# A change to a kernel

A Trainium2 kernel in raw Bass. Each change is traced through the code before it is run; then its result is given, and at the end why.

## The inputs

From the reference program:

~~~python
kernel_name = 'mk_dlrm_tower_d1_rec_r8_4526d2'
~~~

The reference program's inputs, by name, type and shape:

~~~text
dense_ctx: float32 [512, 16]
ids: int32 [512, 32]
tbl_0: float32 [1250, 32]
tbl_1: float32 [1250, 32]
tbl_2: float32 [1250, 32]
tbl_3: float32 [125000, 32]
tbl_4: float32 [12500, 32]
tbl_5: float32 [1250, 32]
tbl_6: float32 [1000, 32]
tbl_7: float32 [12500, 32]
tbl_8: float32 [1250, 32]
tbl_9: float32 [1000, 32]
tbl_10: float32 [1250, 32]
tbl_11: float32 [125000, 32]
tbl_12: float32 [125000, 32]
tbl_13: float32 [1250, 32]
tbl_14: float32 [1250, 32]
tbl_15: float32 [1000, 32]
tbl_16: float32 [125000, 32]
tbl_17: float32 [125000, 32]
tbl_18: float32 [1250, 32]
tbl_19: float32 [1000, 32]
tbl_20: float32 [1250, 32]
tbl_21: float32 [1000, 32]
tbl_22: float32 [1000, 32]
tbl_23: float32 [12500, 32]
tbl_24: float32 [125000, 32]
tbl_25: float32 [1250, 32]
tbl_26: float32 [12500, 32]
tbl_27: float32 [1250, 32]
tbl_28: float32 [125000, 32]
tbl_29: float32 [1000, 32]
tbl_30: float32 [1000, 32]
tbl_31: float32 [1250, 32]
W_top1: float32 [272, 512]
b_top1: float32 [512]
W_top2: float32 [512, 256]
b_top2: float32 [256]
W_top3: float32 [256, 1]
L0_rec_filter_0: float32 [1, 1024, 128]
L0_rec_filter_1: float32 [1, 4096, 128]
~~~

## The kernel

This version passes the check below. Parts that the changes do not touch are left out, as marked.

~~~python
import concourse.bass as bass
from concourse import mybir
from contextlib import ExitStack
P = 128
BATCH, FIELDS, COLS, FEATS = 512, 32, 32, 128
BT = BATCH // P
J = 4
UPT = COLS // J
UNITS = BT * UPT
W = J * P
REP = P // FIELDS
CHUNKS = (FIELDS // 2) // REP
LAST = CHUNKS
PARTS = [(0, 2), (2, CHUNKS), (LAST, LAST + 1)]
NP = len(PARTS)
PRODUCTS = [(0, 1), (1, 2), (2, CHUNKS), (LAST, LAST + 1)]
NPR = len(PRODUCTS)
PARTED = 2
# ... lines 19 to 28 left out
HB = 4
SPT = FIELDS // HB
STEPS = J * SPT
SUMS = 2
YB = 6
TR = 2 * J
OWNERS = ["SVSVSVSV", "SVSVSVSV"]
# ... lines 36 to 42 stand in the diff
AT_UPPER, AT_LOWER, AT_PART_F0 = [6, 5], 7, [3, 5]
AT_HI5, AT_LO5, AT_HI, AT_LO, AT_Z1 = 13, 15, 22, 24, 25
AT_TRANSPOSE, AT_EVACUATE, AT_COPY = 18, 19, 0
# ... lines 46 to 51 stand in the diff
MAC0, SCALED0, SUMS0, FINISHED0 = YB * HB, YB * SUMS, TR, 1
def steps_of(who, q):
    if q < 0:
        return -sum(OWNER[i % STEPS] == who for i in range(q + 1, 0))
# ... lines 56 to 69 left out
def tower(nc, ids, tables, w1a, w1b, w1s, f1, eye, dense_t, wt1, bt1, wt2, bt2, wt3, out):
# ... lines 71 to 75 left out
    with ctx:
        def sb(name, shape, dt=f32):
            return ctx.enter_context(nc.sbuf_tensor(name, shape, dt))
        def sem(name):
            return ctx.enter_context(nc.semaphore(name))
        ids_all = sb("ids_all", [P, BT, FIELDS], i32)
        rows_tiles = [sb(f"rows{t}", [P, FIELDS, COLS]) for t in range(2)]
        rows = rows_tiles[0]
        x_tiles = [sb(f"x{t}", [P, UPT, J, FIELDS]) for t in range(2)]
        ident = sb("ident", [P, P])
        xt = sb("xt", [P, P])
        xt_dram = nc.dram_tensor("xt_dram", (2 * FIELDS, J, P), f32, kind="Internal").ap()
# ... lines 88 to 94 left out
        zq_hi = [sb(f"zq_hi{c}", [P, W], f32r) for c in range(PARTED)]
        zq_lo = [sb(f"zq_lo{c}", [P, W], f32r) for c in range(PARTED)]
        f0q_hi = sb("f0q_hi", [P, PARTED, FEATS], f32r)
        f0q_lo = sb("f0q_lo", [P, PARTED, FEATS], f32r)
        f1_hi = sb("f1_hi", [P, FIELDS * FEATS], f32r)
        f1_lo = sb("f1_lo", [P, FIELDS * FEATS], f32r)
        cur_hi = sb("cur_hi", [P, 2, W], f32r)
        cur_lo = sb("cur_lo", [P, 2, W], f32r)
        scaled = sb("scaled", [P, TR, ROWS, FEATS])
        sums = sb("sums", [P, 2, J, FEATS])
        scratch = scaled[:, :, :, :].rearrange("p t r n -> p (t r n)")
        f1_raw = scratch[:, 0:FIELDS * FEATS]
        fa, fb = [scratch[:, (FIELDS + o * CHUNKS) * FEATS:(FIELDS + (o + 1) * CHUNKS) * FEATS]
                  .rearrange("p (c n) -> p c n", n=FEATS) for o in range(2)]
        raw_end = (FIELDS + 2 * CHUNKS) * FEATS
        first = raw_end
        x_twice = scratch[:, first:first + J * 2 * FIELDS].rearrange("p (j f) -> p j f", j=J)
        twice_eye = scratch[0:2 * FIELDS, first + J * 2 * FIELDS:first + J * 2 * FIELDS + 2 * FIELDS]
# ... lines 113 to 119 stand in the diff
        for per, fields in PICKS:
            size = len(fields) * per * COLS
            small.append(scratch[0:PV, picks_at:picks_at + size])
            picks_at += size
        n_picked = len(PICKED_FIELDS)
        second = 3 * len(PICKS[1][1]) * PICKS[1][0] * COLS // 2
        homes = [b_flat, scratch[:, picks_at:], z[:, :, :].rearrange("p c n -> p (c n)"), scratch[:, picks_at + second:]]
        ids_h = rows_tiles[1][:, :, :].rearrange("p h d -> p (h d)").bitcast(f16).rearrange("p (g n) -> p g n", n=W)
        for (per, fields), home in zip(PICKS, homes):
            size = 3 * len(fields) * per * COLS
            pieces.append(home[0:PV, 0:size // 2].bitcast(bf16).rearrange("p (r s d) -> p r s d", s=3, d=COLS))
        one_hot = scratch[:, TR * ROWS * FEATS - RING * W // 2:].bitcast(bf16).rearrange("p (r n) -> p r n", r=RING)
        diag = f1_lo[:, 0:n_picked * P].rearrange("p (i b) -> p i b", b=P)
        low_at = (CHUNKS + 1) * W - 2 * n_picked * COLS
        low = b_flat[:, low_at:low_at + n_picked * COLS].rearrange("p (i d) -> p i d", d=COLS)
        low_word = b_flat[:, low_at + n_picked * COLS:].bitcast(i32).rearrange("p (i d) -> p i d", d=COLS)
        ids_f = sb("ids_f", [P, FIELDS])
        ones = sb("ones", [P, P], f32r)
        row_of = sb("row_of", [P, sum(sorted({per for per, _ in PICKS}))], i32)
        row_of_f = sb("row_of_f", [P, sum(sorted({per for per, _ in PICKS}))])
# ... lines 140 to 160 stand in the diff
        y_flat = [y[:, :, :].rearrange("p h n -> p (h n)") for y in y_ps]
        order = [(UPT * STEPS - YB + k) % YB for k in range(YB)]
        h1_ps, h2_ps = [[y_flat[bank] for bank in banks]
                        for banks in (order[:MLP1 // P], order[MLP1 // P:])]
# ... lines 165 to 168 left out
        mlp_in = sem("mlp_in")
        dense_cleared = sem("dense_cleared")
        dense_in = sem("dense_in")
# ... lines 172 to 190 left out
        permuted = sem("permuted")
# ... lines 192 to 206 left out
        xt_ready = sem("xt_ready")
        xt_stored = sem("xt_stored")
        a_loaded = sem("a_loaded")
        b_loaded = [sem(f"b{part}_loaded") for part in range(NP)]
        products = sem("products")
        zq_hi_done = [sem(f"zq_hi{c}_done") for c in range(PARTED)]
        zq_lo_done = [sem(f"zq_lo{c}_done") for c in range(PARTED)]
# ... lines 214 to 221 left out
        z1_reduced = sem("z1_reduced")
# ... lines 223 to 226 left out
        sums_done = sem("sums_done")
        last_sum_done = sem("last_sum_done")
        finished = sem("finished")
# ... lines 230 to 236 stand in the diff
        row_ready = sem("row_ready")
        row_copied = sem("row_copied")
        out_stored = sem("out_stored")
        block = ctx.enter_context(nc.Block())
        def batch_tiles(engine, body):
            for t in range(BT):
                body(t, t == BT - 1)
        ids_ps = [y_flat[g][:, 0:len(fields) * P] for g, (_, fields) in enumerate(PICKS)]
        picked_ps = [(y_flat[4:] + [cur_ps, a_ps])[g][:, 0:len(fields) * 3 * COLS].rearrange("p (i s d) -> p i s d", s=3, d=COLS)
                     for g, (_, fields) in enumerate(PICKS)]
# ... lines 247 to 267 left out
        def _(sp):
            sp.dma_start(ids_all[:, :, :], ids.rearrange("(t p) f -> p t f", p=P)).then_inc(ids_in, 16)
            sp.dma_start(ident[:, :], eye).then_inc(eye_in, 16)
# ... lines 271 to 274 left out
            sp.dma_start(fa[:, :, :], w1a).then_inc(f0_in, 16)
            sp.dma_start(fb[:, :, :], w1b).then_inc(f0_in, 16)
            sp.dma_start(f0s[:, :], w1s).then_inc(f0_in, 16)
            for half in range(2):
                part = slice(half * FIELDS // 2, (half + 1) * FIELDS // 2)
                if half == 1:
                    sp.wait_ge(gathered, 16 * len(FIRST_GATHERS))
                sp.dma_start(f1_raw.rearrange("m (h n) -> m h n", n=FEATS)[:, part, :],
                             f1.rearrange("(h m) n -> m h n", m=FEATS)[:, part, :]).then_inc(f1_in[half], 16)
            def spread(unit, first=False):
                here, stored, copied, made, loads_done = [v if first else sp.to_reg(v) for v in (
                    unit, unit * 32, unit - 1, unit * NPR, unit * (16 * REP) - 16 * REP)]
                if not first:
                    sp.wait_ge(a_loaded, loads_done)
                    for part in range(NP):
                        sp.wait_ge(b_loaded[part], loads_done)
                sp.wait_ge(xt_ready, here)
                for half in range(2):
                    dst = xt_dram[half * FIELDS:(half + 1) * FIELDS, :, :]
                    sp.dma_start(bass.AP(dst.tensor, dst.offset, [[P, J], [W, FIELDS], [1, P]]),
                                 xt[:, :]).then_inc(xt_stored, 16)
                sp.wait_ge(xt_stored, stored)
                if not first:
                    sp.wait_ge(a_copied, copied)
                for g in range(REP):
                    src = xt_dram[0:FIELDS, :, :]
                    sp.dma_start(a_rows[g * FIELDS:(g + 1) * FIELDS, :],
                                 bass.AP(src.tensor, src.offset, [[W, FIELDS], [1, W]])).then_inc(a_loaded, 16)
                if not first:
                    sp.wait_ge(products, made)
                for part, (lo_c, hi_c) in enumerate(PARTS):
                    for g in range(REP):
                        group = slice(g * FIELDS, (g + 1) * FIELDS)
                        from_row = FIELDS // 2 if lo_c == LAST else REP * lo_c + g
                        src = xt_dram[from_row:from_row + FIELDS, :, :]
# ... lines 310 to 328 stand in the diff
        def _(pool):
            def gather(h, t):
                pool.indirect_dma_start(
                    out=rows_tiles[t % 2][:, h, :], out_offset=None, in_=tables[h],
                    in_offset=bass.IndirectOffsetOnAxis(ap=ids_all[:, t, h:h + 1], axis=0)).then_inc(gathered, 16)
            at = 0
            for per in sorted({per for per, _ in PICKS}):
                nc.gpsimd.iota(row_of[:, at:at + per], [[1, per]], base=0, channel_multiplier=per).then_inc(rows_counted, 1)
                at += per
# ... lines 338 to 340 left out
            nc.gpsimd.memset(sums[:, 1, :, :], 0.0).then_inc(sums_done, SUMS0)
# ... lines 342 to 344 left out
            def lower_part(unit):
                pool.wait_ge(zq_hi_done[0], unit)
                nc.gpsimd.tensor_tensor(zq_lo[0][:, :], z[:, 0, :], zq_hi[0][:, :].bitcast(f32),
                                        ALU.subtract).then_inc(zq_lo_done[0], 1)
            def add_up(unit, u, pair, tiles=2):
# ... lines 350 to 355 left out
                for n, half in TREES[pair]:
                    nc.gpsimd.tensor_tensor(t[:, :, 0:half, :], t[:, :, 0:half, :], t[:, :, n - half:n, :],
                                            ALU.add).then_inc(pool_chain, 1)
# ... lines 359 to 364 left out
                nc.gpsimd.tensor_tensor(sums[:, u % 2, 2 * pair:2 * pair + tiles, :], t[:, :, 0, :], t[:, :, 1, :],
                                        ALU.add).then_inc(sums_done, tiles)
            lower_part(1)
            def body(t, last):
                per_unit = GATHERS_FIRST if t == 0 else GATHERS
                h = GATHERS_AHEAD if t == 0 else sum(sum(n) for n in GATHERS[EARLY:])
                for u in range(UPT):
                    unit = t * UPT + u
                    if u == EARLY:
                        h = 0
# ... lines 375 to 380 stand in the diff
                                gather(h, to)
                                h += 1
            batch_tiles(pool, body)
        @block.tensor
        def _(pe):
            def transpose(unit, dg, need):
                pe.wait_ge(permuted, need)
                pe.wait_ge(products, unit * NPR)
                pe.wait_ge(hi5_done, unit)
                pe.wait_ge(lo5_done, unit)
                nc.tensor.transpose(a_ps[:, 0:P], x_tiles[unit // UPT % 2][:, dg, :, :], ident[:, :]).then_inc(transposed, 1)
            def layer1(unit, c):
# ... lines 393 to 405 left out
                elif c < LAST:
                    part = [lo_c <= c < hi_c for lo_c, hi_c in PRODUCTS].index(True)
                    pe.wait_ge(products, unit * NPR + part + 1)
                    nc.tensor.matmul(cur_ps[:, :], f0[:, c, :], z[:, c, :],
                                     start=False, stop=False)
                else:
                    pe.wait_ge(lo5_done, unit + 1)
                    nc.tensor.matmul(cur_ps[:, :], f0p[:, :], zp[:, :], start=False, stop=True).then_inc(cur_done, 1)
# ... lines 414 to 420 left out
            for n, (g, k) in enumerate(PICK_STEPS):
# ... lines 422 to 426 left out
                for i in range(len(fields)):
                    last = nc.tensor.matmul(picked_ps[g][:, i, :, :].rearrange("p s d -> p (s d)"),
# ... lines 429 to 440 left out
            for j in range(J):
                last = nc.tensor.transpose(x_ps[0:2 * FIELDS, j * P:(j + 1) * P], x_twice[:, j, :], ident[:, :])
            last.then_inc(first_transposed, 1)
# ... lines 444 to 452 left out
            pe.wait_ge(permuted, 1)
            nc.tensor.transpose(x_ps[:, 0:P], x_tiles[0][:, 1, :, :], ident[:, :]).then_inc(first_xt, 1)
            pe.wait_ge(f0_folded, 2)
            pe.wait_ge(f0_parted, 3)
            for c in (0, 1, 2, LAST, 3):
# ... lines 458 to 465 left out
                last = nc.tensor.matmul(cur_ps[:, :], f0[:, c, :], z[:, c, :], start=(c == 0), stop=(c == 3))
            last.then_inc(cur_done, 1)
            pe.wait_ge(xt_ready, 1)
            pe.wait_ge(f1_split, 1)
            def body(t, last):
                for u in range(UPT):
                    unit = t * UPT + u
                    look, look2 = not (last and u == UPT - 1), not (last and u >= UPT - 2)
                    for q in range(STEPS):
                        j, c = q // SPT, q % SPT
# ... lines 476 to 481 stand in the diff
                            transpose(unit + 2, dg, 2 * ((unit + 2) // UPT) + (3 if first_part else 4))
                        if unit == 0 and q == 0:
                            pe.wait_ge(first_hi, 1)
# ... lines 485 to 489 left out
                        if OWNER[before % STEPS] == "V":
                            pe.wait_ge(macs, t * (UPT * MACS_PU) + (MAC0 + HB * steps_of("V", before)))
                        else:
                            pe.wait_ge(scaled_done, t * (UPT * SCALED_PU) + (SCALED0 + SUMS * steps_of("S", before)))
                        bank = y_flat[step % YB]
                        cols = slice(c * W, (c + 1) * W)
                        hi = cur_hi[:, u % 2, j * P:(j + 1) * P]
                        lo = cur_lo[:, u % 2, j * P:(j + 1) * P]
                        nc.tensor.matmul(bank, hi, f1_hi[:, cols], start=True, stop=False)
                        nc.tensor.matmul(bank, hi, f1_lo[:, cols], start=False, stop=False)
                        if unit == 0 and q == 0:
                            pe.wait_ge(first_lo, 1)
                        elif q == (SPT if unit == 0 else 0):
# ... lines 503 to 551 stand in the diff
                act.wait_ge(transposed, unit - 1)
                act.wait_ge(xt_stored, unit * 32 - 32)
                nc.scalar.copy(xt[:, :], a_ps[:, 0:P]).then_inc(xt_ready, 1)
            def copy_a(unit):
                act.wait_ge(a_loaded, unit * (16 * REP))
                nc.scalar.copy(a_ps[:, :], a_rows[:, :]).then_inc(a_copied, 1)
            def upper_part(unit, c):
                act.wait_ge(products, unit * NPR + c + 1)
                act.wait_ge(cur_done, unit)
                nc.scalar.copy(zq_hi[c][:, :], z[:, 0, :] if c == 0 else cur_ps[:, :]).then_inc(zq_hi_done[c], 1)
            def hi5(unit):
                act.wait_ge(products, unit * NPR + NPR if unit else 3)
                nc.scalar.copy(zp[:, :], a_ps[:, :]).then_inc(hi5_done, 1)
            def hi(unit, parity):
                act.wait_ge(cur_done, unit + 1)
                nc.scalar.activation(cur_hi[:, parity, :], cur_ps[:, :], ACT.Relu).then_inc(hi_done, 1)
            def permute(a, b, t=0):
                nc.scalar.copy(x_tiles[t % 2][:, a:b, :, :].rearrange("p g j h -> p (g j) h"),
                               rows_tiles[t % 2][:, :, a * J:b * J].rearrange("p h d -> p d h")).then_inc(permuted, 1)
            def copy_low(g):
                act.wait_ge(picked, steps_to[g])
# ... lines 573 to 579 stand in the diff
                load_small(act, g, i)
            act.preload_act_table(ACT.Relu)
            act.sem_inc(scaled_done, SCALED0)
            act.wait_ge(rows_counted, len({per for per, _ in PICKS}))
            nc.scalar.copy(row_of_f[:, :], row_of[:, :]).then_inc(picks_ready, 1)
            act.wait_ge(ids_in, 16)
            nc.scalar.copy(ids_f[:, :], ids_all[:, 0, :]).then_inc(picks_ready, 1)
            act.wait_ge(eye_in, 16)
            act.wait_ge(picks_ready, 2)
            for i in range(n_picked // 2):
                h = PICKED_FIELDS[i]
                nc.scalar.mul(diag[:, i, :], ident[:, :], ids_f[:, h:h + 1]).then_inc(diag_done[0], 1)
            def halve_ids(g):
                size = len(PICKS[g][1]) * P
                act.wait_ge(ids_spread, g + 1)
                nc.scalar.copy(ids_h[0:PV, g, 0:size], ids_ps[g][0:PV, 0:size]).then_inc(ids_halved, 1)
            for g in range(len(PICKS)):
                halve_ids(g)
                act.wait_ge(small_in[g], 2 * 16 * len(PICKS[g][1]))
                for piece in CUT_BY["act"][g]:
                    cut_piece(nc.scalar.copy, g, piece).then_inc(cut["act"], 1)
                if g > 0:
                    copy_low(g - 1)
            for r in range(2):
                part = slice(r * FIELDS, (r + 1) * FIELDS)
                src = ident[part, part]
                src = bass.AP(src.tensor, src.offset, [list(src.ap[0]), [0, 2], [1, FIELDS]])
                nc.scalar.copy(twice_eye[part, :].rearrange("p (h i) -> p h i", h=2), src).then_inc(eye_doubled, 1)
            act.wait_ge(eye_doubled, 2)
            row = list(twice_eye.ap[0])
            src = bass.AP(twice_eye.tensor, twice_eye.offset, [row, [FIELDS // 2, 2], [0, REP], [1, FIELDS]])
            nc.scalar.copy(turns[0:2 * FIELDS, 0:2, :].rearrange("p k (g i) -> p k g i", g=REP), src).then_inc(turns_done, 1)
            src = bass.AP(twice_eye.tensor, twice_eye.offset, [row, [REP, CHUNKS], [1, REP], [1, FIELDS]])
            nc.scalar.copy(turns[0:2 * FIELDS, 2:, :].rearrange("p k (g i) -> p k g i", g=REP), src).then_inc(turns_done, 1)
            def upper_of_f1(r):
                act.wait_ge(f1_in[r * 2 // QUARTERS], 16)
                nc.scalar.copy(f1_hi[:, quarter(r)], f1_raw[:, quarter(r)]).then_inc(f1_hi_done, 1)
# ... lines 617 to 625 left out
            nc.scalar.copy(x_first[0:2 * FIELDS, :], x_ps[0:2 * FIELDS, :]).then_inc(x_hi_done, 1)
            permute(1, 2)
            act.wait_ge(first_turned, 1)
            nc.scalar.copy(a_first[:, :], a_ps[:, :]).then_inc(first_a, 1)
            act.wait_ge(first_xt, 1)
            nc.scalar.copy(xt[:, :], x_ps[:, 0:P]).then_inc(xt_ready, 1)
# ... lines 632 to 635 left out
            nc.scalar.activation(cur_hi[:, 0, 0:P], cur_ps[:, 0:P], ACT.Relu).then_inc(first_hi, 1)
            upper_of_f1(3)
            act.wait_ge(first_lo, 1)
            nc.scalar.activation(cur_hi[:, 0, P:W], cur_ps[:, P:W], ACT.Relu).then_inc(hi_done, 1)
            permute(2, EARLY)
            def body(t, last):
                for u in range(UPT):
                    unit = t * UPT + u
                    look, look2 = not (last and u == UPT - 1), not (last and u >= UPT - 2)
                    for q in range(STEPS):
                        j, c = q // SPT, q % SPT
                        step = u * STEPS + q
                        if u == EARLY and not last and q in AT_PERMUTE:
                            half = AT_PERMUTE.index(q)
                            act.wait_ge(gathered, (t + 1) * (16 * FIELDS) + 16 * len(FIRST_GATHERS))
                            act.wait_ge(macs, t * UPT * MACS_PU + MAC0)
                            act.wait_ge(scaled_done, t * UPT * SCALED_PU + SCALED0)
                            permute(half * UPT // 2, (half + 1) * UPT // 2, t + 1)
                        if unit == 0 and q == AT_PERMUTE[0]:
                            permute(EARLY, UPT)
                        if look and q == AT_COPY:
                            copy_a(unit + 1)
                        if look2 and q == AT_EVACUATE:
                            evacuate(unit + 2)
                        if look and q in AT_UPPER:
# ... lines 661 to 667 stand in the diff
                        if OWNER[q] != "S":
                            continue
                        if c == 0:
                            act.wait_ge(sums_done, unit * J + (j + 1))
                        act.wait_ge(y_ready, t * (UPT * STEPS) + (step + 1))
                        row = HB * OWNER[j * SPT:q].count("S")
                        for r in range(HB):
                            h = c * HB + r
                            mul = nc.scalar.mul(scaled[:, (u % 2) * J + j, row + r, :],
                                                y_ps[step % YB][:, r, :], x_tiles[t % 2][:, u, j, h:h + 1])
# ... lines 678 to 695 stand in the diff
                n = 16 * REP
                lo_c, hi_c = PRODUCTS[part]
                load = [a <= lo_c < b for a, b in PARTS].index(True)
                dve.wait_ge(b_loaded[load], unit * n)
                dve.wait_ge(a_copied, unit)
                if lo_c == 1:
                    dve.wait_ge(z1_added, unit)
                    nc.vector.tensor_tensor(cur_ps[:, :], a_ps[:, :], b_rows[:, 1, :], ALU.mult).then_inc(products, 1)
                elif lo_c == LAST:
                    nc.vector.tensor_tensor(a_ps[:, :], a_ps[:, :], b_rows[:, LAST, :], ALU.mult).then_inc(products, 1)
# ... lines 706 to 710 left out
            def first_product(c):
                dve.wait_ge(first_a, 1)
                dve.wait_ge(first_turned, FIRST_ORDER.index(c) + 2)
                dst = a_ps[:, :] if c == LAST else z[:, c, :]
                made = nc.vector.tensor_tensor(dst, y_flat[c], a_first[:, :], ALU.mult)
                made.then_inc(products if c != 2 else first_third, 1)
            def first_lower(cols, done, hi_ready):
                dve.wait_ge(hi_ready, 1)
                nc.vector.scalar_tensor_tensor(cur_lo[:, 0, cols], cur_ps[:, cols], 0.0,
                                               cur_hi[:, 0, cols].bitcast(f32), ALU.max,
                                               ALU.subtract).then_inc(done, 1)
            def lower_part(unit):
                dve.wait_ge(zq_hi_done[1], unit)
                nc.vector.tensor_tensor(zq_lo[1][:, :], cur_ps[:, :], zq_hi[1][:, :].bitcast(f32),
                                        ALU.subtract).then_inc(zq_lo_done[1], 1)
            def lo5(unit):
                half = slice(P // 2, P)
                dve.wait_ge(hi5_done, unit + 1)
                nc.vector.tensor_tensor(zp[half, :], a_ps[half, :], zp[half, :].bitcast(f32),
                                        ALU.subtract).then_inc(lo5_done, 1)
            def lo(unit, parity):
                dve.wait_ge(hi_done, unit + 1)
                nc.vector.scalar_tensor_tensor(cur_lo[:, parity, :], cur_ps[:, :], 0.0,
                                               cur_hi[:, parity, :].bitcast(f32), ALU.max,
                                               ALU.subtract).then_inc(lo_done, 1)
            def rest_of_dense(n):
                p_, raw, start, width = ((dense_p, dense_raw, 2 * FIELDS, 2 * FIELDS),
                                         (wt1_dp, wt1_d_raw, FIELDS, FIELDS),
                                         (wt1_dp, wt1_d_raw, 3 * FIELDS, FIELDS))[n]
                dve.wait_ge(dense_parted, 2)
                part = slice(start, start + width)
                nc.vector.tensor_tensor(p_[part, :], raw[part, :], p_[part, :].bitcast(f32),
                                        ALU.subtract).then_inc(dense_parted, 1)
            def add_z1(unit, u, t):
                flat = z1[:, :, :].rearrange("p j b -> p (j b)")
                if u == 0:
                    nc.vector.tensor_scalar(flat, cur_ps[:, :], 0.0, None, ALU.max).then_inc(z1_added, 1)
                else:
                    dve.wait_ge(z1_added, unit)
                    nc.vector.scalar_tensor_tensor(flat, cur_ps[:, :], 0.0, flat, ALU.max, ALU.add).then_inc(z1_added, 1)
                if u == UPT - 1:
                    dve.wait_ge(z1_added, unit + 1)
                    nc.vector.tensor_reduce(z1_all[:, bass.ts(t, P)], z1[:, :, :].rearrange("p j b -> p b j"),
                                            AX.X, ALU.add).then_inc(z1_reduced, 1)
            def finish(unit, parity, u, final=False):
                dve.wait_ge(sums_done, (unit + 1) * J + SUMS0 - (1 if final else 0))
# ... lines 757 to 760 left out
                else:
                    dve.wait_ge(finished, (unit + 1) + FINISHED0)
                    nc.vector.scalar_tensor_tensor(z2[:, :, :], sums[:, parity, :, :], 0.0, z2[:, :, :],
                                                   ALU.max, ALU.add).then_inc(finished, 1)
            def reduce_z2(unit, slot):
# ... lines 766 to 773 stand in the diff
            nc.vector.tensor_scalar(ones[:, :], ident[:, :], 0.0, 1.0, ALU.mult, ALU.add).then_inc(ones_done, 1)
            dve.wait_ge(picks_ready, 2)
            for i in range(n_picked // 2, n_picked):
                h = PICKED_FIELDS[i]
                nc.vector.tensor_scalar(diag[:, i, :], ident[:, :], ids_f[:, h:h + 1], None,
                                        ALU.mult).then_inc(diag_done[1], 1)
            dve.wait_ge(finished, FINISHED0)
            unused = slice(2 * FIELDS, P)
# ... lines 782 to 785 left out
            def join(g):
                mine = slice(first_of[g], first_of[g] + len(PICKS[g][1]))
                dve.wait_ge(low_copied, g + 1)
                nc.vector.scalar_tensor_tensor(low_word[:, mine, :], picked_ps[g][:, :, 1, :], 256.0, low[:, mine, :],
                                               ALU.mult, ALU.add).then_inc(low_joined, 1)
                dve.wait_ge(low_joined, g + 1)
                for i, h in enumerate(PICKS[g][1]):
                    done = nc.vector.tensor_tensor(rows[:, h, :].bitcast(i32), picked_ps[g][:, i, 0, :].bitcast(i32),
                                                   low_word[:, first_of[g] + i, :], ALU.bitwise_or)
                done.then_inc(joined, 1)
            widths = sorted({per for per, _ in PICKS})
            for n, (g, k) in enumerate(PICK_STEPS):
                per, fields = PICKS[g]
                size = len(fields) * P
                row = sum(w for w in widths if w < per) + k
# ... lines 801 to 807 left out
                nc.vector.tensor_scalar(one_hot[0:PV, n % RING, 0:size], ids_h[0:PV, g, 0:size],
                                        row_of_f[0:PV, row:row + 1], None, ALU.is_equal).then_inc(one_hot_done, 1)
# ... lines 810 to 823 left out
            for r in (1, 3):
                part = slice(r * FIELDS, (r + 1) * FIELDS)
                nc.vector.tensor_tensor(f0p[part, :], f0s[part, :], f0p[part, :].bitcast(f32),
                                        ALU.subtract).then_inc(f0_parted, 1)
            lower = slice(FIELDS, 2 * FIELDS)
            dve.wait_ge(x_hi_done, 1)
            nc.vector.tensor_tensor(x_first[lower, :], x_ps[lower, :], x_first[lower, :].bitcast(f32),
                                    ALU.subtract).then_inc(x_lo_done, 1)
# ... lines 832 to 841 left out
            def body(t, last):
                for u in range(UPT):
                    unit = t * UPT + u
                    look = not (last and u == UPT - 1)
                    for q in range(STEPS):
# ... lines 847 to 852 left out
                        if look and q in AT_PRODUCT:
                            product(unit + 1, AT_PRODUCT.index(q))
# ... lines 855 to 859 left out
                            dve.wait_ge(f0_folded, 2)
                            nc.vector.tensor_copy(f0q_hi[:, :, :], f0[:, 0:PARTED, :]).then_inc(f0q_hi_done, 1)
                        if unit == 0 and q == AT_PART_F0[1]:
# ... lines 863 to 870 stand in the diff
                            add_z1(unit + 1, (u + 1) % UPT, t)
                        if OWNER[q] != "V":
                            continue
                        start = "V" not in OWNER[j * SPT:q]
                        if start:
                            dve.wait_ge(scaled_done, t * (UPT * SCALED_PU)
                                        + (SCALED0 + SUMS * steps_of("S", u * STEPS + j * SPT - 1) + 1))
                        dve.wait_ge(y_ready, t * (UPT * STEPS) + (step + 1))
                        for r in range(HB):
                            h = c * HB + r
                            a = scaled[:, (u % 2) * J + j, r % SUMS, :]
                            if not (start and r < SUMS):
                                dve.wait_ge(macs, t * (UPT * MACS_PU)
                                            + (MAC0 + HB * steps_of("V", step - 1) + r - SUMS + 1))
                            nc.vector.scalar_tensor_tensor(a, y_ps[step % YB][:, r, :], x_tiles[t % 2][:, u, j, h:h + 1], a,
                                                           ALU.mult, ALU.add).then_inc(macs, 1)
            batch_tiles(dve, body)
            dve.wait_ge(scaled_done, SCALED0 + UNITS * SCALED_PU)
            dve.wait_ge(macs, MAC0 + UNITS * MACS_PU)
            last_rows = scaled[:, TR - 1, :, :].rearrange("p r n -> p n r")
            nc.vector.tensor_reduce(sums[:, (UNITS - 1) % 2, J - 1, :], last_rows, AX.X,
# ... lines 892 to 897 stand in the diff
    from concourse import mybir as _mybir
    from concourse.bass_utils import run_bass_kernel_spmd as _run
    nc = _bacc.Bacc("TRN2", target_bir_lowering=False, num_devices=1)
# ... lines 901 to 906 left out
    s = REP * _np.arange(CHUNKS)[None, :, None] + _np.arange(REP)[:, None, None]
# ... lines 908 to 931 left out
~~~

## The check

Each version is built for the chip and then run in the instruction-level simulator with its race detector on. The run must end, and the outputs must be finite and agree with the reference within bounds. A version can fail by a data race, a semaphore race, a deadlock, NaN or inf, wrong values, a read of memory that it has not written, or a refusal by the build. The simulator fills memory that was never written with NaN and refuses most reads of bytes that still belong to an earlier tile.

## Change 1, to the kernel above

~~~diff
--- before.py
+++ after.py
@@ -36,7 +36,7 @@
 OWNER = "".join(OWNERS[j // 2] for j in range(J))
 ROWS = max(o.count("S") for o in OWNERS) * HB
 MLP1, MLP2, DENSE = 512, 256, 16
-Z2_PARTS = [(0, BT - 1), (BT - 1, BT)]
+AHEAD = (BT - 1) * P
 AT_PERMUTE = [8, 14]
 AT_PRODUCT = [2, 4, 9, 11]
 AT_LAYER1 = {13: 1, 14: 2, 16: 3, 17: 0, 20: LAST}
@@ -46,6 +46,10 @@
 AT_FINISH = 30
 AT_DENSE, AT_DENSE_REST = 24, 27
 EARLY = UPT - 2
+DENSE_FROM, WEIGHTS_FROM = UNITS - 5, UNITS - 4
+AT_WT2, AT_WT1 = (UNITS - 5, (5, 20)), (UNITS - 4, (5, 20))
+AT_DENSE_UNIT = UNITS - 5
+AT_Z1_HI, AT_Z1_LO, AT_Z2T, AT_Z2T_HI, AT_Z2T_LO = 4, 8, 6, 12, 16
 GATHERS = [(2, 4), (2, 2), (2, 2), (2, 2), (2, 2), (2, 0), (2, 2), (2, 2)]
 GATHERS_AHEAD = 10
 GATHERS_FIRST = [(2, 2), (2, 2), (2, 2), (2, 2), (2, 2), (2, 0), (2, 2), (2, 2)]
@@ -113,7 +117,6 @@
         turns_at = FIELDS * FEATS - (CHUNKS + 2) * P
         turns = f1_lo[:, turns_at:FIELDS * FEATS].rearrange("p (k m) -> p k m", m=P)
         x_first = cur_hi[:, 1, :]
-        a_first = sb("a_first", [P, W])
         picks_at = first + J * 2 * FIELDS + 2 * FIELDS
         small, pieces = [], []
         b_flat = b_rows[:, :, :].rearrange("p c n -> p (c n)")
@@ -140,21 +143,29 @@
         z1 = sb("z1", [P, J, P])
         z2 = sb("z2", [P, J, FEATS])
         z1_all = sb("z1_all", [P, BT * P])
+        a_first = z1_all
         z2_all = sb("z2_all", [P, BT + 1, FEATS])
-        z2_t = sb("z2_t", [P, BATCH])
-        dense_raw = sb("dense_raw", [P, BATCH])[:, :]
-        wt1_d_raw = sb("wt1_d_raw", [P, MLP1])[:, :]
+        z2_t = sb("z2_t", [P, P])
+        dense_raw, wt1_d_raw = [x_tiles[0][:, :, :, :].rearrange("p g j h -> p (g j h)")[:, i * W:(i + 1) * W] for i in range(2)]
         dense_p = sb("dense_p", [P, BATCH], f32r)
         wt1_dp = sb("wt1_dp", [P, MLP1], f32r)
-        wt1_sb = sb("wt1_sb", [P, 2, MLP1])
-        wt2_sb = sb("wt2_sb", [P, MLP1 // P, MLP2])
+        wt2_hi = sb("wt2_hi", [P, MLP1 // P, MLP2], f32r)
+        wt2_lo = sb("wt2_lo", [P, MLP1 // P, MLP2], f32r)
+        wt1_hi = sb("wt1_hi", [P, 2, MLP1], f32r)
+        wt1_lo = [sb(f"wt1_lo{k}", [P, MLP1], f32r) for k in range(2)]
+        wt1_raw = rows_tiles[0][:, :, :].rearrange("p (k h) d -> p k (h d)", k=2)
+        wt2_raw = rows_tiles[1][:, :, :].rearrange("p (k h) d -> p k (h d)", k=MLP1 // P)
+        z1_hi, z1_lo = cur_hi[:, 0, :], cur_lo[:, 0, :]
+        z2t_hi, z2t_lo = [part[:, 0:AHEAD] for part in (zq_hi[0], zq_lo[0])]
         wt3_sb = sb("wt3_sb", [P, MLP2 // P])
-        bt1_sb = sb("bt1_sb", [P, MLP1 // P])
         bt2_sb = sb("bt2_sb", [P, MLP2 // P])
-        h1_size, h2_size = MLP1 // P * BATCH, MLP2 // P * BATCH
-        h1 = scratch[:, 0:h1_size].rearrange("p (k b) -> p k b", b=BATCH)
-        h2 = scratch[:, h1_size:h1_size + h2_size].rearrange("p (k b) -> p k b", b=BATCH)
-        y_row = scratch[0:1, h1_size + h2_size:h1_size + h2_size + BATCH]
+        h1_hi, h1_lo = [part[:, 0:MLP1 // P * AHEAD].rearrange("p (k b) -> p k b", b=AHEAD) for part in (f1_hi, f1_lo)]
+        at, late = 0, []
+        for blocks, width in ((MLP1 // P, P), (MLP1 // P, P), (MLP1 // P, P), (MLP2 // P, AHEAD), (MLP2 // P, P)):
+            late.append(scratch[:, at:at + blocks * width].rearrange("p (k b) -> p k b", b=width))
+            at += blocks * width
+        h1_part, h1_sum, h1_last, h2_ahead, h2_last = late
+        y_row = scratch[0:1, at:at + BATCH]
         y_ps = [ctx.enter_context(nc.psum_tensor(f"y_ps{i}", [P, HB, FEATS], f32)) for i in range(YB)]
         cur_ps = ctx.enter_context(nc.psum_tensor("cur_ps", [P, W], f32))
         a_ps = ctx.enter_context(nc.psum_tensor("a_ps", [P, W], f32))
@@ -230,7 +241,21 @@
         z2_reduced = sem("z2_reduced")
         z2t_ready = sem("z2t_ready")
         z2t_copied = sem("z2t_copied")
+        z2t_hi_done = sem("z2t_hi_done")
+        z2t_lo_done = sem("z2t_lo_done")
+        z1_hi_done = sem("z1_hi_done")
+        z1_lo_done = sem("z1_lo_done")
+        wt_in = sem("wt_in")
+        wt1_hi_done = sem("wt1_hi_done")
+        wt1_lo_done = sem("wt1_lo_done")
+        wt2_hi_done = sem("wt2_hi_done")
+        wt2_lo_done = sem("wt2_lo_done")
         h1_ready = sem("h1_ready")
+        h1_hi_done = sem("h1_hi_done")
+        h1_lo_done = sem("h1_lo_done")
+        h1_last_ready = sem("h1_last_ready")
+        h1_part_done = sem("h1_part_done")
+        h1_added = sem("h1_added")
         h1_done = sem("h1_done")
         h2_ready = sem("h2_ready")
         h2_done = sem("h2_done")
@@ -310,19 +335,27 @@
                         src = bass.AP(src.tensor, src.offset, [[W, FIELDS], [REP * W, hi_c - lo_c], [1, W]])
                         sp.dma_start(b_rows[group, lo_c:hi_c, :], src).then_inc(b_loaded[part], 16)
             spread(1, first=True)
+            sp.dma_start(wt3_sb[:, :], wt3).then_inc(mlp_in, 16)
+            sp.dma_start(bt2_sb[:, :], bt2).then_inc(mlp_in, 16)
+            with sp.Fori(2, DENSE_FROM) as unit:
+                spread(unit)
             sp.wait_ge(dense_cleared, 2)
             for g in range(REP):
                 part = slice(g * FIELDS, g * FIELDS + DENSE)
                 sp.dma_start(dense_raw[part, :], dense_t).then_inc(dense_in, 16)
                 sp.dma_start(wt1_d_raw[part, :], wt1[2 * P:2 * P + DENSE, :]).then_inc(dense_in, 16)
-            sp.dma_start(wt1_sb[:, :, :], wt1[0:2 * P, :].rearrange("(k p) n -> p k n", p=P)).then_inc(mlp_in, 16)
-            sp.dma_start(wt2_sb[:, :, :], wt2.rearrange("(k p) n -> p k n", p=P)).then_inc(mlp_in, 16)
-            sp.dma_start(wt3_sb[:, :], wt3).then_inc(mlp_in, 16)
-            sp.dma_start(bt1_sb[:, :], bt1).then_inc(mlp_in, 16)
-            sp.dma_start(bt2_sb[:, :], bt2).then_inc(mlp_in, 16)
-            with sp.Fori(2, UNITS) as unit:
+            with sp.Fori(DENSE_FROM, WEIGHTS_FROM) as unit:
                 spread(unit)
-            sp.wait_ge(row_copied, 1)
+            sp.wait_ge(permuted, 2 * BT + 2)
+            sp.dma_start(wt2_raw, wt2.rearrange("(k p) n -> p k n", p=P)).then_inc(wt_in, 16)
+            sp.dma_start(wt1_raw, wt1[0:2 * P, :].rearrange("(k p) n -> p k n", p=P)).then_inc(wt_in, 16)
+            for g in range(2):
+                row = g * FIELDS + DENSE
+                sp.dma_start(wt1_d_raw[row:row + 1, :], bt1.rearrange("p (o m) -> o m p", o=1),
+                             allow_slow_non_contiguous=True).then_inc(dense_in, 16)
+            with sp.Fori(WEIGHTS_FROM, UNITS) as unit:
+                spread(unit)
+            sp.wait_ge(row_copied, 2)
             sp.dma_start(out.rearrange("b o -> o b"), y_row).then_inc(out_stored, 16)
             sp.wait_ge(out_stored, 16)
         @block.gpsimd
@@ -375,6 +408,18 @@
                     to = t + 2 if u >= EARLY else t + 1
                     for pair in range(2):
                         add_up(unit, u, pair, tiles=1 if last and u == UPT - 1 and pair == 1 else 2)
+                        if pair == 1 and unit == (BT - 1) * UPT - 1:
+                            nc.gpsimd.memset(dense_raw, 1.0).then_inc(dense_cleared, 1)
+                            nc.gpsimd.memset(wt1_d_raw, 0.0).then_inc(dense_cleared, 1)
+                        if last and pair == 1 and unit == AT_WT2[0]:
+                            pool.wait_ge(wt2_hi_done, 2)
+                            nc.gpsimd.tensor_tensor(wt2_lo[:, :, :], wt2_raw, wt2_hi[:, :, :].bitcast(f32),
+                                                    ALU.subtract).then_inc(wt2_lo_done, 1)
+                        if last and pair == 1 and unit == AT_WT1[0]:
+                            pool.wait_ge(wt1_hi_done, 2)
+                            for k in range(2):
+                                nc.gpsimd.tensor_tensor(wt1_lo[k][:, :], wt1_raw[:, k, :], wt1_hi[:, k, :].bitcast(f32),
+                                                        ALU.subtract).then_inc(wt1_lo_done, 1)
                         if to < BT:
                             for _ in range(per_unit[u][pair]):
                                 pool.wait_ge(permuted, 2 * to + 2 if to > 1 else 3)
@@ -476,6 +521,11 @@
                         step = u * STEPS + q
                         if look and q in AT_LAYER1:
                             layer1(unit + 1, AT_LAYER1[q])
+                        if unit == UNITS - 1 and q == AT_Z2T:
+                            pe.wait_ge(z2_reduced, BT)
+                            for i in range(BT - 1):
+                                last_z2t = nc.tensor.transpose(a_ps[:, i * P:(i + 1) * P], z2_all[:, i + 1, :], ident[:, :])
+                            last_z2t.then_inc(z2t_ready, 1)
                         if look2 and q == AT_TRANSPOSE:
                             dg = (u + 2) % UPT
                             first_part = dg < (EARLY if unit + 2 < UPT else UPT // 2)
@@ -503,49 +553,58 @@
                             pe.wait_ge(lo_done, unit + 1)
                         nc.tensor.matmul(bank, lo, f1_hi[:, cols], start=False, stop=True).then_inc(y_ready, 1)
             batch_tiles(pe, body)
-            pe.wait_ge(mlp_in, 16 * 5)
             pe.wait_ge(dense_parted, 5)
-            pe.wait_ge(z1_reduced, BT)
-            pe.wait_ge(xt_ready, UNITS - 1)
-            def transpose_z2(part):
-                lo_t, hi_t = Z2_PARTS[part]
-                pe.wait_ge(z2_reduced, hi_t + 1)
-                if part > 0:
-                    pe.wait_ge(z2t_copied, part)
-                for t in range(lo_t, hi_t):
-                    last = nc.tensor.transpose(a_ps[:, t * P:(t + 1) * P], z2_all[:, t + 1, :], ident[:, :])
-                last.then_inc(z2t_ready, 1)
-            transpose_z2(0)
+            pe.wait_ge(z1_lo_done, 1)
+            pe.wait_ge(wt1_lo_done, 2)
+            pe.wait_ge(z2t_lo_done, 1)
+            ahead, rest = slice(0, AHEAD), slice(AHEAD, BATCH)
             for m in range(MLP1 // P):
                 cols = slice(m * P, (m + 1) * P)
                 pe.wait_ge(macs, (BT - 1) * UPT * MACS_PU + MAC0 + HB * steps_of("V", UPT * STEPS - YB + m))
                 pe.wait_ge(scaled_done, (BT - 1) * UPT * SCALED_PU + SCALED0
                            + SUMS * steps_of("S", UPT * STEPS - YB + m))
-                nc.tensor.matmul(h1_ps[m], wt1_sb[:, 0, cols], z1_all[:, :], start=True, stop=False)
+                nc.tensor.matmul(h1_ps[m], wt1_hi[:, 0, cols], z1_hi, start=True, stop=False)
+                nc.tensor.matmul(h1_ps[m], wt1_lo[0][:, cols], z1_hi, start=False, stop=False)
+                nc.tensor.matmul(h1_ps[m], wt1_hi[:, 0, cols], z1_lo, start=False, stop=False)
                 nc.tensor.matmul(h1_ps[m], wt1_dp[:, cols], dense_p[:, :], start=False, stop=False)
-            for part, (lo_t, hi_t) in enumerate(Z2_PARTS):
-                b = slice(lo_t * P, hi_t * P)
-                if part > 0:
-                    transpose_z2(part)
-                pe.wait_ge(z2t_copied, part + 1)
-                for m in range(MLP1 // P):
-                    last = nc.tensor.matmul(h1_ps[m][:, b], wt1_sb[:, 1, m * P:(m + 1) * P], z2_t[:, b],
-                                            start=False, stop=(part == 1))
-                    if part == 1:
-                        last.then_inc(h1_ready, 1)
+                nc.tensor.matmul(h1_ps[m][:, ahead], wt1_hi[:, 1, cols], z2t_hi, start=False, stop=False)
+                nc.tensor.matmul(h1_ps[m][:, ahead], wt1_lo[1][:, cols], z2t_hi, start=False, stop=False)
+                nc.tensor.matmul(h1_ps[m][:, ahead], wt1_hi[:, 1, cols], z2t_lo, start=False, stop=True).then_inc(h1_ready, 1)
             pe.wait_ge(macs, MAC0 + UNITS * MACS_PU)
             pe.wait_ge(scaled_done, SCALED0 + UNITS * SCALED_PU)
+            pe.wait_ge(wt2_lo_done, 1)
+            for m in range(MLP2 // P):
+                cols = slice(m * P, (m + 1) * P)
+                for k in range(MLP1 // P):
+                    pe.wait_ge(h1_hi_done, k + 1)
+                    nc.tensor.matmul(h2_ps[m][:, ahead], wt2_hi[:, k, cols], h1_hi[:, k, :], start=(k == 0), stop=False)
+                    nc.tensor.matmul(h2_ps[m][:, ahead], wt2_lo[:, k, cols], h1_hi[:, k, :], start=False, stop=False)
+                if m == 0:
+                    pe.wait_ge(z2_reduced, BT + 1)
+                    nc.tensor.transpose(a_ps[:, rest], z2_all[:, BT, :], ident[:, :]).then_inc(z2t_ready, 1)
+            pe.wait_ge(z2t_copied, 1)
+            for m in range(MLP1 // P):
+                done = nc.tensor.matmul(a_ps[:, m * P:(m + 1) * P], wt1_raw[:, 1, m * P:(m + 1) * P], z2_t[:, :],
+                                        start=(m == 0), stop=(m == MLP1 // P - 1))
+            done.then_inc(h1_last_ready, 1)
+            for m in range(MLP2 // P):
+                for k in range(MLP1 // P):
+                    pe.wait_ge(h1_lo_done, k + 1)
+                    done = nc.tensor.matmul(h2_ps[m][:, ahead], wt2_hi[:, k, m * P:(m + 1) * P], h1_lo[:, k, :],
+                                            start=False, stop=(k == MLP1 // P - 1))
+                done.then_inc(h2_ready, 1)
             for m in range(MLP2 // P):
                 for k in range(MLP1 // P):
                     pe.wait_ge(h1_done, k + 1)
-                    last = nc.tensor.matmul(h2_ps[m], wt2_sb[:, k, m * P:(m + 1) * P], h1[:, k, :],
+                    done = nc.tensor.matmul(h1_ps[m][:, 0:P], wt2_raw[:, k, m * P:(m + 1) * P], h1_last[:, k, :],
                                             start=(k == 0), stop=(k == MLP1 // P - 1))
-                last.then_inc(h2_ready, 1)
-            for k in range(MLP2 // P):
-                pe.wait_ge(h2_done, k + 1)
-                last = nc.tensor.matmul(cur_ps[0:1, :], wt3_sb[:, k:k + 1], h2[:, k, :],
-                                        start=(k == 0), stop=(k == MLP2 // P - 1))
-            last.then_inc(row_ready, 1)
+                done.then_inc(h2_ready, 1)
+            pe.wait_ge(mlp_in, 16 * 2)
+            for part, (dst, h2) in enumerate(((cur_ps[0:1, ahead], h2_ahead), (a_ps[0:1, 0:P], h2_last))):
+                for k in range(MLP2 // P):
+                    pe.wait_ge(h2_done, part * (MLP2 // P) + k + 1)
+                    done = nc.tensor.matmul(dst, wt3_sb[:, k:k + 1], h2[:, k, :], start=(k == 0), stop=(k == MLP2 // P - 1))
+                done.then_inc(row_ready, 1)
         @block.scalar
         def _(act):
             def evacuate(unit):
@@ -573,7 +632,7 @@
                 nc.scalar.copy(low[:, first_of[g]:first_of[g] + len(PICKS[g][1]), :],
                                picked_ps[g][:, :, 2, :]).then_inc(low_copied, 1)
             def part_dense():
-                act.wait_ge(dense_in, 16 * 2 * REP)
+                act.wait_ge(dense_in, 16 * 2 * REP + 16 * 2)
                 nc.scalar.copy(dense_p[:, :], dense_raw).then_inc(dense_parted, 1)
                 nc.scalar.copy(wt1_dp[:, :], wt1_d_raw).then_inc(dense_parted, 1)
             for g, i in ACT_LOADS:
@@ -661,7 +720,21 @@
                             upper_part(unit + 1, AT_UPPER.index(q))
                         if look and q == AT_HI5:
                             hi5(unit + 1)
-                        if unit == 1 and q == AT_DENSE:
+                        if unit == AT_WT2[0] and q in AT_WT2[1]:
+                            blocks = slice(2 * AT_WT2[1].index(q), 2 * AT_WT2[1].index(q) + 2)
+                            act.wait_ge(wt_in, 16 * 2)
+                            nc.scalar.copy(wt2_hi[:, blocks, :], wt2_raw[:, blocks, :]).then_inc(wt2_hi_done, 1)
+                        if unit == AT_WT1[0] and q in AT_WT1[1]:
+                            k = AT_WT1[1].index(q)
+                            act.wait_ge(wt_in, 16 * 2)
+                            nc.scalar.copy(wt1_hi[:, k, :], wt1_raw[:, k, :]).then_inc(wt1_hi_done, 1)
+                        if unit == UNITS - 1 and q == AT_Z1_HI:
+                            act.wait_ge(z1_reduced, BT)
+                            nc.scalar.copy(z1_hi, z1_all[:, :]).then_inc(z1_hi_done, 1)
+                        if unit == UNITS - 1 and q == AT_Z2T_HI:
+                            act.wait_ge(z2t_ready, 1)
+                            nc.scalar.copy(z2t_hi, a_ps[:, 0:AHEAD]).then_inc(z2t_hi_done, 1)
+                        if unit == AT_DENSE_UNIT and q == AT_DENSE:
                             part_dense()
                         if look and q == AT_HI:
                             hi(unit + 1, (u + 1) % 2)
@@ -678,18 +751,28 @@
                             if (r + 1) % (HB // SUMS) == 0:
                                 mul.then_inc(scaled_done, 1)
             batch_tiles(act, body)
-            for part, (lo_t, hi_t) in enumerate(Z2_PARTS):
-                b = slice(lo_t * P, hi_t * P)
-                act.wait_ge(z2t_ready, part + 1)
-                nc.scalar.copy(z2_t[:, b], a_ps[:, b]).then_inc(z2t_copied, 1)
+            ahead, rest = slice(0, AHEAD), slice(AHEAD, BATCH)
+            act.wait_ge(sums_done, SUMS0 + (UNITS - 1) * J)
             for m in range(MLP1 // P):
                 act.wait_ge(h1_ready, m + 1)
-                nc.scalar.activation(h1[:, m, :], h1_ps[m], ACT.Relu, bias=bt1_sb[:, m:m + 1]).then_inc(h1_done, 1)
+                nc.scalar.activation(h1_hi[:, m, :], h1_ps[m][:, ahead], ACT.Relu).then_inc(h1_hi_done, 1)
+                nc.scalar.copy(h1_part[:, m, :], h1_ps[m][:, rest]).then_inc(h1_part_done, 1)
+            act.wait_ge(z2t_ready, 2)
+            nc.scalar.copy(z2_t[:, :], a_ps[:, rest]).then_inc(z2t_copied, 1)
+            for m in range(MLP1 // P):
+                act.wait_ge(h1_added, m + 1)
+                nc.scalar.activation(h1_last[:, m, :], h1_sum[:, m, :], ACT.Relu).then_inc(h1_done, 1)
+            act.wait_ge(mlp_in, 16 * 2)
             for m in range(MLP2 // P):
                 act.wait_ge(h2_ready, m + 1)
-                nc.scalar.activation(h2[:, m, :], h2_ps[m], ACT.Relu, bias=bt2_sb[:, m:m + 1]).then_inc(h2_done, 1)
+                nc.scalar.activation(h2_ahead[:, m, :], h2_ps[m][:, ahead], ACT.Relu, bias=bt2_sb[:, m:m + 1]).then_inc(h2_done, 1)
+            for m in range(MLP2 // P):
+                act.wait_ge(h2_ready, MLP2 // P + m + 1)
+                nc.scalar.activation(h2_last[:, m, :], h1_ps[m][:, 0:P], ACT.Relu, bias=bt2_sb[:, m:m + 1]).then_inc(h2_done, 1)
             act.wait_ge(row_ready, 1)
-            nc.scalar.copy(y_row, cur_ps[0:1, :]).then_inc(row_copied, 1)
+            nc.scalar.copy(y_row[:, ahead], cur_ps[0:1, ahead]).then_inc(row_copied, 1)
+            act.wait_ge(row_ready, 2)
+            nc.scalar.copy(y_row[:, rest], a_ps[0:1, 0:P]).then_inc(row_copied, 1)
         @block.vector
         def _(dve):
             def product(unit, part):
@@ -766,8 +849,6 @@
                 dve.wait_ge(finished, (unit + 1) + (FINISHED0 + 1))
                 nc.vector.tensor_reduce(z2_all[:, slot, :], z2[:, :, :].rearrange("p j n -> p n j"),
                                         AX.X, ALU.add).then_inc(z2_reduced, 1)
-            nc.vector.memset(dense_raw, 0.0).then_inc(dense_cleared, 1)
-            nc.vector.memset(wt1_d_raw, 0.0).then_inc(dense_cleared, 1)
             dve.sem_inc(macs, MAC0)
             nc.vector.memset(z2[:, :, :], 0.0).then_inc(finished, FINISHED0)
             dve.wait_ge(eye_in, 16)
@@ -863,8 +944,15 @@
                             dve.wait_ge(f0q_hi_done, 1)
                             nc.vector.tensor_tensor(f0q_lo[:, :, :], f0[:, 0:PARTED, :], f0q_hi[:, :, :].bitcast(f32),
                                                     ALU.subtract).then_inc(f0q_lo_done, 1)
-                        if last and u in (2, 3, 4) and q == AT_DENSE_REST:
-                            rest_of_dense(u - 2)
+                        if last and u in (4, 5, 6) and q == AT_DENSE_REST:
+                            rest_of_dense(u - 4)
+                        if unit == UNITS - 1 and q == AT_Z1_LO:
+                            dve.wait_ge(z1_hi_done, 1)
+                            nc.vector.tensor_tensor(z1_lo, z1_all[:, :], z1_hi.bitcast(f32), ALU.subtract).then_inc(z1_lo_done, 1)
+                        if unit == UNITS - 1 and q == AT_Z2T_LO:
+                            dve.wait_ge(z2t_hi_done, 1)
+                            nc.vector.tensor_tensor(z2t_lo, a_ps[:, 0:AHEAD], z2t_hi.bitcast(f32),
+                                                    ALU.subtract).then_inc(z2t_lo_done, 1)
                         if look and q == AT_LO:
                             lo(unit + 1, (u + 1) % 2)
                         if look and q == AT_Z1:
@@ -892,6 +980,16 @@
                                     ALU.add).then_inc(last_sum_done, 1)
             finish(UNITS - 1, (UNITS - 1) % 2, UPT - 1, final=True)
             reduce_z2(UNITS - 1, BT)
+            for m in range(MLP1 // P):
+                dve.wait_ge(h1_hi_done, m + 1)
+                dve.wait_ge(h1_part_done, m + 1)
+                nc.vector.scalar_tensor_tensor(h1_lo[:, m, :], h1_ps[m][:, 0:AHEAD], 0.0, h1_hi[:, m, :].bitcast(f32),
+                                               ALU.max, ALU.subtract).then_inc(h1_lo_done, 1)
+            dve.wait_ge(h1_last_ready, 1)
+            for m in range(MLP1 // P):
+                dve.wait_ge(h1_part_done, m + 1)
+                nc.vector.tensor_tensor(h1_sum[:, m, :], a_ps[:, m * P:(m + 1) * P], h1_part[:, m, :],
+                                        ALU.add).then_inc(h1_added, 1)
 def kernel(**inputs):
     import numpy as _np
     import concourse.bacc as _bacc
~~~

### Trace

1. Hunks in order:
- Constants: `AHEAD` = 384; `DENSE_FROM` = 27, `WEIGHTS_FROM` = 28; weight splits at units 27 and 28; new slots at unit 31.
- `a_first` becomes `z1_all`; `dense_raw`, `wt1_d_raw` become halves of `x_tiles[0]`; raw weights live in `rows_tiles`; `z1_hi/lo` in `cur_hi/lo[:,0]`; `z2t_hi/lo` in `zq_hi/lo[0]`; `h1_hi/lo` in `f1_hi/lo`; late buffers in `scaled`.
- New semaphores.
- SP: three loops; dense, weight and bias loads moved.
- Pool: two memsets, low halves of the weights.
- PE: early z2 transpose at unit 31; new tail.
- Act: weight halves, z1/z2 halves, new tail.
- DVE: memsets removed, low halves, tail additions.

2. Space and views. Removed per partition: 512 + 384 + 512 + 512 + 1024 + 1024 + 4 = 3972 words. Added: 4 × 1024 = 4096. Growth is 496 bytes; left-out allocations prevent an exact total, but the visible ones come to roughly 190 KiB. `rows_tiles` holds 1024 words: 2×512 and 4×256 fit. `x_tiles[0]` holds 1024 = 2×512. Late buffers take 512·3 + 768 + 256 = 2560, plus 512 for `y_row`: 3072 words of `scaled`, that is slots 0 and half of 1 (2048 words each).

3. Is `x_tiles[0]` free when Pool clears it? Batch tile 2 uses it in units 16 to 23; tile 3 uses `x_tiles[1]`. The memsets follow `add_up(23, ..)` pair 1. Its waits lie in left-out lines, but it sums all scaled rows of j = 2, 3 of unit 23, which the last muls and macs write. Later permutes stop at t + 1 = 3, into `x_tiles[1]`. No later writer other than the DMAs exists, and SP holds those with `sp.wait_ge(dense_cleared, 2)`, met by exactly two increments.

4. Bias through the dense matmul. `dense_raw` is 1.0 outside the dense rows. Bias goes to rows 16 and 48 of `wt1_d_raw`. The wt1 remainder is taken in partitions 32..63 and 96..127, the dense remainder in 64..127. Row 16 gives 1·bias high, row 48 gives 1·bias low; rows 80 and 112 have weight 0 and a zero remainder of 1.0. Other spare rows have weight 0. The bias DMA writes a [1,512] row from [1,4,128] in m, p order, 512 elements both; `xt_dram` stores already use unequal dims with equal counts. The sum comes out as z + bias.

5. `dense_in`: 8 DMAs of 16 plus 2 of 16 = 160, which is what `part_dense` waits for. The full total leaves no partial meeting of the wait.

6. Do the SP moves deadlock? After `spread(26)`, SP waits for Pool's unit 23, which needs no later `spread`. `spread(27)` needs `xt_ready` 27 (evacuated in unit 25) and products 108 (unit 26's, made in unit 25). Then `permuted` 10: four permutes for tile 0 plus six; the PE formula agrees, 2·3+4 = 10, reached in unit 22. The weights are issued before act's unit 27, q = 5 wait on `wt_in`, 32. `copy_a(28)` needs `spread(28)`, behind DMA issues only. No cycle.

7. `rows_tiles` under the weight DMAs: `permuted` 10 means every permute has read its rows; gathers stop at `if to < BT`. Act splits wt2 at unit 27 and wt1 at 28; Pool waits for count 2 of each before subtracting. PE waits `wt1_lo_done` 2 and `wt2_lo_done` 1, covering the high halves transitively.

8. `z1_hi` over `cur_hi[:,0]`: unit 30 (parity 0) is still being read by PE when `z1_reduced` reaches 4, at unit 30 q ≥ 25. Can act overwrite it early? Act's write stands at unit 31 q = 4, after its own `y_ready` waits for q = 0 and 2 of unit 31. Matmuls complete in program order per the Trainium skill's page on TensorE, so all of unit 30 has been read. DVE's `z1_lo` follows `z1_hi_done`.

9. The early z2 transpose into `a_ps`. PE's last `layer1(31, LAST)` waited `lo5_done` 32, and `hi5` precedes it; no copy, product or evacuation occurs in unit 31. Act reads after `z2t_ready` 1, DVE after `z2t_hi_done`, one at a time in the bank. `zq_hi[0]` and `zq_lo[0]` were last consumed by `layer1(31, 0)` at unit 30, q = 17, before that transpose. `z2_reduced` 4 covers slots 0..3; the reduce call is left out, but the old tail used the same count for the same slots.

10. `a_first` in `z1_all`: written by act and read by `first_product` on DVE before the unit loop; the first z1 reduction is by DVE in unit 6. Same shape, later on the same queue, with semaphore chains between.

11. PE tail, banks. `order` = [4,5,0,1,2,3]: h1 in 4, 5, 0, 1; h2 in 2, 3. Each h1 bank waits for its V and S steps 250 + m. Columns 384:512 receive z1 and dense only. Act reads h1 bank m twice; DVE waits both `h1_hi_done` and `h1_part_done` before reading it, so no two engines share the bank.

12. `h1_hi` overwrites `f1_hi`, still read by unit 31? `h1_ready` comes after every step's matmul in PE order, which closes it; `h1_lo` follows `h1_hi_done`. `h1_part` in slots 0, 1: act waits `sums_done` 8 + 31·4 = 132, so Pool has finished unit 30's slots 0..3. Unit 31 uses 4..7.

13. `a_ps` with `start=(m == 0)` over four column groups. The Trainium skill's page on PSUM says such a start clears bits for the whole bank on the quadrants written. The m = 0 output covers 128 partitions, so groups 1..3 find clear bits and overwrite, including columns 384:512 left by the transpose. PE waits `z2t_copied` first, so act has read that transpose.

14. h2: each bank is started once, at k = 0 with `h1_hi`, and later adds `h1_lo` without start. Bank 4 and 5 reuse for `h1_ps[m][:, 0:P]` follows `h1_lo_done` 4 and `h1_done`, so all their readers are over. `a_ps[0:1, 0:P]` waits `h2_done` 3 and 4, behind `h1_added` 4. `cur_ps` has no reader left.

15. Tail order: act needs h1_ready, z2t_ready 2, h1_added, h2_ready 1..4, row_ready. PE supplies z2t_ready after `h1_hi_done` and `z2_reduced` 5; DVE does its final reduction, then h1_lo, then h1_sum after `h1_last_ready`. Nothing waits backwards. SP waits `row_copied` 2, both copies' total.

16. Operands: every f32r pair is matched (high/low parts); the fp32 matmuls use raw fp32 with `z2_t`, `h1_last`, `h2`. Pool touches SBUF only; DVE takes at most one PSUM input each time. Dropped low·low terms match the existing scheme. The riskiest new access is `z1_hi` over live `cur_hi`, closed by act's `y_ready` wait at unit 31, q = 2; next is Pool's memset of `x_tiles[0]`, resting on partly unseen waits. No fault was found; a pass is the forecast.

Verdict before the run: it passes the check (chance of passing: 83 in 100).

### Result

The version passed the check.

## Why change 1 passed

A near version failed with a data race:

~~~text
RaceCondition: Single-core race (core 0)
WRITE(scaled) without proper synchronization with prior op READ(scaled) which is Pool instruction #400, but this WRITE is only synchronized with Pool instructions through #396.
Prior Instruction I-1331 :  PL TensorTensor out=[dt.float32@sums_set:[[1024, 128], [1, 256]]] in=[dt.float32@scaled_set:[[16384, 128], [2048, 2], [1, 128]], dt.float32@scaled_set+128:[[16384, 128], [2048, 2], [1, 128]]] op=AluOpType.add  update:S[sums_done]+=2
Current Instruction I-10026 : ACT TensorCopy out=[dt.float32@scaled_set:[[16384, 128], [1, 128]]] in=[dt.float32@y_ps4_set+384:[[512, 128], [1, 128]]]  update:S[h1_part_done]++1
~~~

From that version to this one:

~~~diff
--- before.py
+++ after.py
@@ -753,4 +753,5 @@
             batch_tiles(act, body)
             ahead, rest = slice(0, AHEAD), slice(AHEAD, BATCH)
+            act.wait_ge(sums_done, SUMS0 + (UNITS - 1) * J)
             for m in range(MLP1 // P):
                 act.wait_ge(h1_ready, m + 1)
~~~

The place that could most easily break is `nc.scalar.copy(h1_part[:, m, :], h1_ps[m][:, rest])`. `h1_part` is `scratch[:, 0:512]`, the front of slot 0 of `scaled`, which unit 30 fills and Pool sums.

Act's other printed waits do not cover that sum. Before its multiplies of unit 31 it waits `sums_done` at `unit * J + (j + 1)`, at most 124 + 4 = 128, which is the 8 of `SUMS0` plus units 0 to 29. `h1_ready` orders the copy after the matmuls, and PE's printed waits before it are not on the unit-30 sums.

The added `act.wait_ge(sums_done, SUMS0 + (UNITS - 1) * J)` asks for 8 + 31 × 4 = 132, so unit 30's four slots are summed first.

The near version differs only in that line. Its message names the pair: a Pool add reading `scaled` from offset 0 with slot step 2048, and Act's copy into `scaled` offset 0 that increments `h1_part_done`. Act was synchronized with Pool only through #396, and the read is #400. That this add belongs to unit 30, pair 0, is likely from its offsets: parity 0, slots 0 and 1.

The rule is the message's: a write must be synchronized with the earlier read. `h1_sum`, which DVE writes in slot 0, inherits the order through `h1_part_done`.

The trace in hindsight. The forecast was right. Step 12 decided it: it gave 8 + 31·4 = 132 and named unit 30's slots 0..3, the very wait the near version lacked.

Step 2 is false in "the visible ones come to roughly 190 KiB": the printed `sb` allocations, `row_of` tables aside, come to 42,276 words, about 165 KiB. `a_rows`, `b_rows`, `z` and others are allocated in left-out lines.

Step 12 is loose in "`h1_part` in slots 0, 1": its 512 words lie wholly in slot 0, and it is the late buffers together that reach into slot 1.

Step 16 named `z1_hi` as the riskiest access; the near run shows a real race at `h1_part`.

Step 3 rested on Pool waits in left-out lines, and step 9 on the left-out `reduce_z2` call. The pass settles both doubts, and the space total, for the build and simulator only; no run on a chip is shown.

To carry over. When a kernel's tail reuses a working buffer, find each engine still reading it in the loop and check that the new writer waits for a count that shows that reader's last read of those bytes complete, directly or through an engine that has itself waited for such a count; waits on other engines that have not, or on the previous round of the same semaphore, do not cover it.
